# A change to a kernel

A Trainium2 kernel in Tile for eight cores. Each change is traced through the code before it is run; then its result is given, and at the end why.

## The inputs

From the reference program:

~~~python
kernel_name = 'mk_flamingo_gated_d1_seqx_r4_38a899'
~~~

The reference program's inputs, by name, type and shape, before any split over the cores:

~~~text
x: bfloat16 [8, 256, 256]
ctx_512: bfloat16 [8, 256, 128]
g_xattn: bfloat16 [1]
g_ffn: bfloat16 [1]
L0_xattn_Wq: bfloat16 [256, 256]
L0_xattn_bq: bfloat16 [256]
L0_xattn_Wk: bfloat16 [128, 256]
L0_xattn_bk: bfloat16 [256]
L0_xattn_Wv: bfloat16 [128, 256]
L0_xattn_bv: bfloat16 [256]
L0_xattn_Wo: bfloat16 [256, 256]
L0_xattn_bo: bfloat16 [256]
L0_ffn_w1: bfloat16 [8, 256, 704]
L0_ffn_w3: bfloat16 [8, 256, 704]
L0_ffn_w2: bfloat16 [8, 704, 256]
~~~

## The kernel

This version passes the check below.

~~~python
from concourse import bass, mybir
from concourse.libnrt import ArmIdentity, get_dma_mask_from_physical
BF = mybir.dt.bfloat16
F32 = mybir.dt.float32
ALU = mybir.AluOpType
ACT = mybir.ActivationFunctionType
AX = mybir.AxisListType
GROUPS = [list(range(8))]
EIGHT = ("core_a", "core_b", "hbm")
PLACE = {a.logical: a.pa for a in (ArmIdentity(k, n=128) for k in range(128))}
LIMIT = 78.0
EPS_ROOTS = (0.050537109375, 0.00244140625)
def split_mask(mask, n):
    engines = [k for k in range(16) if mask >> k & 1]
    return [sum(1 << k for k in engines[i::n]) for i in range(n)]
def input_shard_spec():
    return {
        "x": (EIGHT, None, None),
        "ctx_512": (EIGHT, None, None),
        "L0_ffn_w1": (EIGHT, None, None),
        "L0_ffn_w3": (EIGHT, None, None),
        "L0_ffn_w2": (EIGHT, None, None),
    }
def kernel(tc, ins, outs):
    nc = tc.nc
    with (
        tc.sbuf_pool(name="const", bufs=1) as cp,
        tc.sbuf_pool(name="work", bufs=2) as wp,
        tc.sbuf_pool(name="pt", bufs=8) as ptp,
        tc.psum_pool(name="ps_s", bufs=2) as pss,
        tc.psum_pool(name="ps_m", bufs=4) as psm,
    ):
        with tc.manual_schedule():
            body(tc, nc, ins, outs[0], cp, wp, ptp, pss, psm)
def body(tc, nc, ins, out, cp, wp, ptp, pss, psm):
    xcr = cp.tile([128, 2, 257], BF, name="xcr")
    rsr = cp.tile([128, 2], F32, name="rsr")
    every = cp.tile([128, 2, 8, 256], BF, name="every")
    safe_all = cp.tile([16, 8, 4], BF, name="safe_all")
    xcr_x = cp.tile([128, 2, 257], BF, name="xcr_x")
    rsr_x = cp.tile([128, 2], F32, name="rsr_x")
    every_x = cp.tile([128, 2, 8, 256], BF, name="every_x")
    brow = cp.tile([128, 2, 16, 32], BF, name="brow")
    nc.vector.memset(brow[:], 0.0)
    ones = cp.tile([128, 256], BF, name="ones")
    nc.vector.memset(ones[:], 1.0)
    zeros = cp.tile([128, 272], BF, name="zeros")
    nc.vector.memset(zeros[:], 0.0)
    wk_pad = cp.tile([128, 16, 32], BF, name="wk_pad")
    nc.vector.memset(wk_pad[:, :, 16:32], 0.0)
    wq_pad = cp.tile([128, 2, 16, 32], BF, name="wq_pad")
    nc.vector.memset(wq_pad[:, :, :, 16:32], 0.0)
    member = cp.tile([128, 4], BF, name="member")
    nc.vector.memset(member[:], 0.0)
    for j in range(4):
        nc.vector.memset(member[32 * j:32 * j + 32, j:j + 1], 1.0)
    bv_row = cp.tile([128, 256], BF, name="bv_row")
    nc.vector.memset(bv_row[:], 0.0)
    wo = cp.tile([128, 3, 256], BF, name="wo")
    nc.vector.memset(wo[:, 2, :], 0.0)
    wo_c = cp.tile([128, 3, 259], BF, name="wo_c")
    nc.vector.memset(wo_c[:, :, 0:2], 0.0)
    wo_sum = cp.tile([128, 3], F32, name="wo_sum")
    wo_mean = cp.tile([128, 3], F32, name="wo_mean")
    xm = cp.tile([128, 2, 259], BF, name="xm")
    for k, root in enumerate(EPS_ROOTS):
        nc.gpsimd.memset(xm[:, :, k:k + 1], root)
    v_aug = cp.tile([128, 2, 16, 17], BF, name="v_aug")
    nc.vector.memset(v_aug[:, :, :, 16:17], 1.0)
    x_sb = cp.tile([128, 2, 256], BF, name="x_sb")
    x_in = ins["x"][0, :, :].rearrange("(p t) d -> t p d", t=2)
    nc.sync.dma_start(out=x_sb[:, 0, :], in_=x_in[0])
    ctx_sb = cp.tile([128, 2, 128], BF, name="ctx_sb")
    nc.scalar.dma_start(out=ctx_sb[:], in_=ins["ctx_512"][0, :, :].rearrange("(p k) c -> p k c", k=2))
    wk_sb = cp.tile([128, 256], BF, name="wk_sb")
    nc.sync.dma_start(out=wk_sb[:], in_=ins["L0_xattn_Wk"][:, :])
    wq_sb = cp.tile([128, 2, 256], BF, name="wq_sb")
    nc.scalar.dma_start(out=wq_sb[:], in_=ins["L0_xattn_Wq"][:, :].rearrange("(k p) c -> p k c", p=128))
    nc.scalar.preload_act_table(ACT.Exp)
    nc.sync.dma_start(out=x_sb[:, 1, :], in_=x_in[1])
    g_sb = cp.tile([128, 2], BF, name="g_sb")
    nc.sync.dma_start(out=g_sb[:, 0:1], in_=ins["g_xattn"][:].unsqueeze(0).partition_broadcast(128))
    nc.sync.dma_start(out=g_sb[:, 1:2], in_=ins["g_ffn"][:].unsqueeze(0).partition_broadcast(128))
    wv_sb = cp.tile([128, 256], BF, name="wv_sb")
    nc.sync.dma_start(out=wv_sb[:], in_=ins["L0_xattn_Wv"][:, :])
    nc.sync.dma_start(out=bv_row[0:1, :], in_=ins["L0_xattn_bv"][:].unsqueeze(0))
    nc.sync.dma_start(out=wo[0:1, 2, :], in_=ins["L0_xattn_bo"][:].unsqueeze(0))
    for k in range(2):
        nc.sync.dma_start(out=wo[:, k, :], in_=ins["L0_xattn_Wo"][k * 128:k * 128 + 128, :])
    w1_sb = cp.tile([128, 2, 768], BF, name="w1_sb")
    w3_sb = cp.tile([128, 2, 768], BF, name="w3_sb")
    w2_sb = cp.tile([128, 6, 256], BF, name="w2_sb")
    nc.sync.dma_start(out=w1_sb[:, :, 0:704], in_=ins["L0_ffn_w1"][0, :, :].rearrange("(k p) f -> p k f", p=128))
    for k in range(2):
        nc.sync.dma_start(out=w3_sb[:, k, 0:704], in_=ins["L0_ffn_w3"][0, k * 128:k * 128 + 128, :])
    nc.sync.dma_start(out=w2_sb[:, 0:5, :], in_=ins["L0_ffn_w2"][0, 0:640, :].rearrange("(k p) f -> p k f", p=128))
    nc.sync.dma_start(out=w2_sb[0:64, 5, :], in_=ins["L0_ffn_w2"][0, 640:704, :])
    mhalf = cp.tile([128, 1], F32, name="mhalf")
    nc.gpsimd.memset(mhalf[:], -0.5)
    for i, b in ((1, "L0_xattn_bk"), (0, "L0_xattn_bq")):
        nc.gpsimd.dma_start(out=brow[0:1, i, :, 0:16], in_=ins[b][:].unsqueeze(0).rearrange("o (h i) -> o h i", i=16))
    ident = cp.tile([128, 128], BF, name="ident")
    nc.gpsimd.affine_select(
        out=ident[:], in_=ones[:, 0:128], compare_op=ALU.is_equal, fill=0.0, base=0,
        pattern=[[-1, 128]], channel_multiplier=1,
    )
    tg = cp.tile([128, 2], F32, name="tg")
    warm = psm.tile([128, 256], F32, name="warm", tag="m")
    def warm_up(n):
        for _ in range(n):
            nc.tensor.matmul(warm[:], lhsT=ones[:, 0:128], rhs=ones[:], start=True, stop=True)
    def turn(src, dst, evac, wide=False):
        n = src.shape[1] // 128
        if wide:
            ps = pss.tile([128, 2048], BF, name="ps_t", tag="s")[:, 0:n * 128].rearrange("p (k c) -> p k c", k=n)
        else:
            ps = psm.tile([128, n, 128], BF, name="ps_t", tag="m")
        for k in range(n):
            nc.tensor.transpose(ps[:, k, :], src[:, k * 128:(k + 1) * 128], ident[:])
        evac(out=dst, in_=ps[:, :, :])
    def power(rs):
        nc.gpsimd.tensor_tensor(out=rs[:], in0=rs[:], in1=mhalf[:], op=ALU.pow)
    def rstd(var, name, eps, engine=nc.gpsimd):
        rs = wp.tile([128, 1], F32, name=name)
        engine.tensor_scalar(out=rs[:], in0=var, scalar1=eps, scalar2=None, op0=ALU.add)
        power(rs)
        return rs
    ctxT = cp.tile([128, 2, 128], BF, name="ctxT")
    kT = cp.tile([128, 4, 256], BF, name="kT")
    km = cp.tile([128, 4], F32, name="km")
    km4 = cp.tile([128, 4, 4], BF, name="km4")
    qTs = [cp.tile([128, 4, 128], BF, name=f"qT{t}") for t in range(2)]
    safes = [cp.tile([128, 1], F32, name=f"safe{g}") for g in range(4)]
    mvs = [cp.tile([128, 2], F32, name=f"mv{t}") for t in range(2)]
    xnTs = [cp.tile([128, 2, 128], BF, name=f"xnT{t}") for t in range(2)]
    wk_l = wk_pad[:].rearrange("p h i -> p (h i)")
    wq_l = wq_pad[:].rearrange("p k h i -> p k (h i)")
    b_l = brow[:].rearrange("p b h i -> p b (h i)")
    V, A = nc.vector.tensor_copy, nc.scalar.copy
    def stats(t):
        st = wp.tile([128, 6], F32, name="st")
        nc.vector.bn_stats(out=st[:], in_=x_sb[:, t, :])
        nc.vector.bn_aggr(out=mvs[t][:], in_=st[:])
    def normed(t, rs, engine=nc.vector):
        xn = wp.tile([128, 256], BF, name="xn")
        engine.tensor_scalar(out=xn[:], in0=x_sb[:, t, :], scalar1=mvs[t][:, 0:1], scalar2=rs[:], op0=ALU.subtract, op1=ALU.mult)
        return xn
    def bias(ps, b, c, n):
        nc.tensor.matmul(ps, lhsT=b_l[:, b, c * 128:(c + 1) * 128], rhs=ones[:, 0:n], start=True, stop=False)
    def idle(ps, n):
        for _ in range(n):
            nc.tensor.matmul(ps, lhsT=zeros[:, 0:128], rhs=ones[:, 0:ps.shape[1]], start=False, stop=False)
    def key(ps, c):
        nc.tensor.matmul(ps, lhsT=wk_l[:, c * 128:(c + 1) * 128], rhs=ctxT[:], start=False, stop=True)
    def query(ps, t, c):
        for k in range(2):
            nc.tensor.matmul(ps, lhsT=wq_l[:, k, c * 128:(c + 1) * 128], rhs=xnTs[t][:, k, :], start=False, stop=(k == 1))
    def bound_keys(c, n, src):
        nc.vector.tensor_reduce(out=km[:, c:c + n], in_=src, axis=AX.X, op=ALU.max, apply_absolute_value=True)
        nc.gpsimd.tensor_tensor(
            out=km4[:, c:c + n, :], in0=km[:, c:c + n].unsqueeze(2).to_broadcast([128, n, 4]),
            in1=member[:].unsqueeze(1).to_broadcast([128, n, 4]), op=ALU.mult,
        )
    def largest(qm, src):
        nc.vector.tensor_reduce(out=qm, in_=src, axis=AX.X, op=ALU.max, apply_absolute_value=True)
    def bound(c2, qm, b_ps):
        for cc in range(2):
            nc.tensor.matmul(
                b_ps[:, 4 * cc:4 * cc + 4], lhsT=qm[:, cc:cc + 1].to_broadcast([128, 128]), rhs=km4[:, 2 * c2 + cc, :],
                start=True, stop=True,
            )
    def judge(g, b_ps, limit):
        ok = wp.tile([128, 8], F32, name="ok")
        nc.vector.tensor_scalar(
            out=ok[:], in0=b_ps, scalar1=limit, scalar2=None, op0=ALU.is_le, op1=ALU.min, accum_out=safes[g][:],
        )
    def rest(ps, n):
        for _ in range(n):
            nc.tensor.matmul(ps, lhsT=zeros[:, 0:128], rhs=zeros[:, 0:ps.free_size()], start=True, stop=True)
    def queries(t, c2):
        ps = psm.tile([128, 264], F32, name="q_ps", tag="m")
        for cc in range(2):
            q = ps[:, cc * 128:cc * 128 + 128]
            bias(q, 0, c2 * 2 + cc, 128)
            query(q, t, c2 * 2 + cc)
        return ps
    def largest_queries(ps):
        qm = wp.tile([128, 2], BF, name="qm")
        largest(qm[:], ps[:, 0:256].rearrange("p (c q) -> p c q", c=2))
        return qm
    def judge_queries(t, c2, ps):
        judge(2 * t + c2, ps[:, 256:264], 4.0 * LIMIT)
    def keep_queries(t, c2, ps, scale=1.0, engine=nc.vector):
        engine.tensor_scalar(
            out=qTs[t][:, c2 * 2:c2 * 2 + 2, :], in0=ps[:, 0:256].rearrange("p (c q) -> p c q", c=2),
            scalar1=scale, scalar2=0.25, op0=ALU.mult, op1=ALU.mult,
        )
    def value_tile():
        return psm.tile([128, 2, 256], F32, name="ps_v", tag="m")
    def values(ps, k):
        nc.tensor.matmul(ps[:, k, :], lhsT=ctxT[:, k, :], rhs=wv_sb[:], start=True, stop=False)
        nc.tensor.matmul(ps[:, k, :], lhsT=ones[:, 0:128], rhs=bv_row[:], start=False, stop=True)
    def keep_values(ps, k):
        nc.vector.tensor_copy(out=v_aug[:, k, :, 0:16], in_=ps[:, k, :].rearrange("p (h i) -> p h i", i=16))
    pts = {}
    o_pss = {}
    ycs = {}
    oTs = {}
    rls = {}
    def scores_in(n, shift=None, between=None):
        t, c2, jp = n // 4, n // 2 % 2, n % 2
        s_ps = pss.tile([128, 2, 2, 2, 128], F32, name="s_ps", tag="s")
        if shift is not None:
            for jj in range(2):
                j = jp * 2 + jj
                for cc in range(2):
                    nc.tensor.matmul(
                        s_ps[:, jj, cc, :, :], lhsT=minus[32 * j:32 * j + 16, :],
                        rhs=shift[32 * j:32 * j + 16, c2 * 2 + cc, :].unsqueeze(1).to_broadcast([16, 2, 128]),
                        start=(cc == 0), stop=False,
                    )
        for cc in range(2):
            if between is not None and cc == 1:
                between()
            for kc in range(2):
                for jj in range(2):
                    j, c = jp * 2 + jj, c2 * 2 + cc
                    nc.tensor.matmul(
                        s_ps[:, jj, cc, kc, :],
                        lhsT=kT[32 * j:32 * j + 16, c, kc * 128:(kc + 1) * 128],
                        rhs=qTs[t][32 * j:32 * j + 16, c, :],
                        start=(shift is None), stop=(shift is None or (cc == 1 and kc == 1)),
                    )
        return s_ps
    def scores_out(n, s_ps, shift=None):
        t, c2 = n // 4, n // 2 % 2
        pt = ptp.tile([128, 2, 2, 2, 128], BF, name="pt")
        if n < 4 and shift is None:
            nc.scalar.activation(out=pt[:], in_=s_ps[:], func=ACT.Exp, scale=safes[n // 2][:])
        else:
            nc.scalar.activation(out=pt[:], in_=s_ps[:], func=ACT.Exp)
        pts[n] = pt
    def scores(n, shift=None):
        scores_out(n, scores_in(n, shift), shift)
    def open_sum(t, c2):
        o_pss[t, c2] = psm.tile([128, 8, 17], F32, name="o_ps", tag="m")[:, :, :]
    def start_sum(t, c2, extra=0):
        if (t, c2) not in o_pss:
            open_sum(t, c2)
        for k in range(1 + extra):
            nc.tensor.matmul(o_pss[t, c2], lhsT=zeros[:, 0:128], rhs=zeros[:, 0:136], start=(k == 0), stop=False)
    def weighted(n, extra=0):
        t, c2, jp = n // 4, n // 2 % 2, n % 2
        o_ps = o_pss[t, c2]
        for _ in range(extra):
            nc.tensor.matmul(o_ps, lhsT=zeros[:, 0:128], rhs=zeros[:, 0:136], start=False, stop=False)
        for jj in range(2):
            for cc in range(2):
                h = cc * 4 + jp * 2 + jj
                for kc in range(2):
                    nc.tensor.matmul(
                        o_ps[:, h, :], lhsT=pts[n][:, jj, cc, kc, :], rhs=v_aug[:, kc, c2 * 8 + h, :],
                        start=False, stop=(jp == 1 and jj == 1 and cc == 1 and kc == 1),
                    )
    ons = {}
    def reciprocals(t, c2):
        if c2 == 0:
            oTs[t] = wp.tile([128, 2, 128], BF, name="oT")
            ons[t] = wp.tile([128, 16, 16], BF, name="on")
        rls[t, c2] = wp.tile([128, 8], F32, name="rl")
        nc.vector.reciprocal(out=rls[t, c2][:], in_=o_pss[t, c2][:, :, 16])
    def divide(t, c2):
        nc.vector.tensor_tensor(
            out=ons[t][:, c2 * 8:c2 * 8 + 8, :], in0=o_pss[t, c2][:, :, 0:16],
            in1=rls[t, c2][:].unsqueeze(2).to_broadcast([128, 8, 16]), op=ALU.mult,
        )
    def turn_o(t, c0, n, wide=False):
        turn(ons[t][:].rearrange("p h i -> p (h i)")[:, c0 * 128:(c0 + n) * 128], oTs[t][:, c0:c0 + n, :], V, wide)
    def turn_half(t, c2, back=None):
        if back is None:
            back = pss.tile([128, 2048], BF, name="back_ps", tag="s")[:, 0:128]
        nc.tensor.transpose(back, ons[t][:, c2 * 8:c2 * 8 + 8, :].rearrange("p h i -> p (h i)"), ident[:])
        nc.vector.tensor_copy(out=oTs[t][:, c2, :], in_=back)
    def sum_wo(k, n):
        nc.vector.tensor_reduce(out=wo_sum[:, k:k + n], in_=wo[:, k:k + n, :], axis=AX.X, op=ALU.add)
    def average_wo(k, n, engine):
        engine.tensor_scalar(
            out=wo_mean[:, k:k + n], in0=wo_sum[:, k:k + n], scalar1=1.0 / 256.0, scalar2=None, op0=ALU.mult,
        )
    def centre_wo(k, engine=nc.vector):
        engine.tensor_scalar(
            out=wo_c[:, k, 2:258], in0=wo[:, k, :], scalar1=wo_mean[:, k:k + 1], scalar2=tg[:, 0:1],
            op0=ALU.subtract, op1=ALU.mult,
        )
    def centred_bias(t):
        ycs[t] = psm.tile([128, 259], F32, name="yc_ps", tag="m")
        nc.tensor.matmul(ycs[t][:], lhsT=ident[:], rhs=xm[:, t, :], start=True, stop=False)
        nc.tensor.matmul(ycs[t][:], lhsT=ones[:, 0:128], rhs=wo_c[:, 2, :], start=False, stop=False)
    def centred(t, c2):
        nc.tensor.matmul(ycs[t][:], lhsT=oTs[t][:, c2, :], rhs=wo_c[:, c2, :], start=False, stop=(c2 == 1))
    def send(src, to, sem):
        return cc_.remote_dma_broadcast_einops(to, src, remote_sem=sem, rearrange="R (S i) d -> S (R i) d")
    def send_xc(t, to, sem):
        xc = wp.tile([128, 257], BF, name="xc")
        nc.scalar.copy(out=xc[:], in_=ycs[t][:, 2:259])
        return send(xc[:], to[:, t, :], sem), xc
    def add_mean(xcm):
        x2 = wp.tile([128, 256], BF, name="x2")
        nc.vector.tensor_tensor(out=x2[:], in0=xcm[:, 0:256], in1=xcm[:, 256:257].to_broadcast([128, 256]), op=ALU.add)
        return x2[:]
    def squares(t):
        sq = wp.tile([128, 258], BF, name="sq")
        rs = wp.tile([128, 1], F32, name="rsf")
        nc.scalar.activation(out=sq[:], in_=ycs[t][:, 0:258], func=ACT.Square, scale=1.0 / 16.0, accum_out=rs[:])
        return rs
    def gate(rs):
        scal = wp.tile([128, 1], F32, name="scal")
        nc.vector.tensor_tensor(out=scal[:], in0=rs, in1=tg[:, 1:2], op=ALU.mult)
        return scal
    def ffn_up(ps, w, xT, lo, hi):
        for f in range(lo, hi):
            for k in range(2):
                nc.tensor.matmul(
                    ps(f), lhsT=w[:, k, f * 128:f * 128 + 128], rhs=xT[:, k, :], start=(k == 0), stop=(k == 1),
                )
    def wide_ps():
        p = pss.tile([128, 1024], F32, name="u_ps", tag="s")
        return lambda f, n=1: p[:, f * 128:(f + n) * 128]
    def part_ps(f0, n0):
        p = psm.tile([128, n0 * 128], F32, name="g_ps", tag="m")
        return lambda f, n=1: p[:, (f - f0) * 128:(f - f0 + n) * 128]
    def turn_ps():
        return psm.tile([128, 2, 128], BF, name="turn_ps", tag="m")
    def ffn_norm(xc, rs):
        xs = wp.tile([128, 256], BF, name="xs")
        nc.vector.tensor_scalar(out=xs[:], in0=xc[:, 0:256], scalar1=rs, scalar2=None, op0=ALU.mult)
        return xs
    def ffn_turn(xs, evac, name):
        ps = turn_ps()
        xT = wp.tile([128, 2, 128], BF, name=name)
        for k in range(2):
            nc.tensor.transpose(ps[:, k, :], xs[:, k * 128:k * 128 + 128], ident[:])
        evac(out=xT[:], in_=ps[:])
        return xT
    def ffn_keep(u_sb, u, f, n, evac):
        evac(out=u_sb[:, f:f + n, :].rearrange("p f c -> p (f c)"), in_=u(f, n))
    def ffn_silu(g, f, n=2):
        sg = wp.tile([128, n * 128], BF, name=f"sg{n}", bufs=4 // n + 1)
        nc.scalar.activation(out=sg[:], in_=g(f, n), func=ACT.Silu)
        return sg
    def ffn_act(hT, sg, u, f, n=2):
        nc.vector.tensor_tensor(out=hT[:, f:f + n, :].rearrange("p f c -> p (f c)"), in0=sg[:], in1=u, op=ALU.mult)
    def ffn_down(f_ps, hT, lo, hi):
        for f in range(lo, hi):
            nc.tensor.matmul(f_ps, lhsT=hT[:, f, :], rhs=w2_sb[:, f, :], start=(f == 0), stop=(f == 5))
    def ffn_out(x2, f_ps, scal):
        res = wp.tile([128, 256], BF, name="res")
        nc.vector.scalar_tensor_tensor(out=res[:], in0=f_ps, scalar=scal[:], in1=x2, op0=ALU.mult, op1=ALU.add)
        return res
    out_t = out[:, :, :].rearrange("b (p t) d -> t p b d", t=2)
    def keep_own(t, res, queue):
        queue.dma_start(out=out_t[t][0:16].rearrange("i b d -> b i d"), in_=res[:])
    def send_home(t, res, sems):
        for arm in tc.SwitchCoreId([mybir.EngineType.Pool, mybir.EngineType.SP], n=128):
            me = arm.logical % 8
            first = arm.logical - me
            home = PLACE[first]
            assert all(PLACE[first + r].die_id == home.die_id for r in range(4))
            if me > 0:
                sem = sems[0] if me < 4 else sems[-1]
                cc_.remote_dma_fused([
                    bass.RemoteDMATransfer(
                        dma_engine_mask=mask,
                        srcs=[res[b * 16:(b + 1) * 16, :]],
                        dsts=[bass.Dst(every[me * 16:(me + 1) * 16, t, b, :], rid=arm.pa.rid, pnc=home.pnc, write_sem=sem.sem)],
                    )
                    for b, mask in enumerate(split_mask(get_dma_mask_from_physical(arm.pa.phys, home.phys), 8))
                ])
            else:
                for sem, lo, hi, stores in (
                    (sems[0], 1, 4, ((1, 4),)), (sems[1], 4, 8, ((4, 6), (6, 8))),
                ):
                    cc_.wait_inc(sem, sum(
                        get_dma_mask_from_physical(PLACE[first + r].phys, home.phys).bit_count() for r in range(lo, hi)
                    ), acquire=[every[lo * 16:hi * 16, t, :, :]])
                    for a, b in stores:
                        nc.sync.dma_start(out=out_t[t][a * 16:b * 16], in_=every[a * 16:b * 16, t, :, :])
    warm_up(8)
    stats(0)
    rs0 = rstd(mvs[0][:, 1:2], "rs", 1e-5, nc.vector)
    turn(ctx_sb[:].rearrange("p k c -> p (k c)"), ctxT[:], A)
    nc.vector.tensor_copy(out=wk_pad[:, :, 0:16], in_=wk_sb[:].rearrange("p (h i) -> p h i", i=16))
    k0 = [pss.tile([128, 1024], F32, name="k0_ps", tag="s") for c in range(2)]
    for c in range(2):
        bias(k0[c][:, 0:256], 1, c, 256)
    nc.gpsimd.tensor_copy(out=wq_pad[:, :, :, 0:16], in_=wq_sb[:].rearrange("p k (h i) -> p k h i", i=16))
    for c in range(2):
        key(k0[c][:, 0:256], c)
        nc.scalar.copy(out=kT[:, c, :], in_=k0[c][:, 0:256])
    xn0 = normed(0, rs0)
    stats(1)
    rs1 = rstd(mvs[1][:, 1:2], "rs", 1e-5)
    turn(xn0[:], xnTs[0][:], V)
    q00 = [psm.tile([128, 128], F32, name="q00_ps", tag="m") for c in range(2)]
    twin = psm.tile([128, 264], F32, name="twin_ps", tag="m")
    bias(twin[:, 0:128], 0, 0, 128)
    for c in range(2):
        bias(q00[c][:], 0, c, 128)
    query(twin[:, 0:128], 0, 0)
    bias(twin[:, 128:256], 0, 1, 128)
    query(twin[:, 128:256], 0, 1)
    for c in range(2):
        query(q00[c][:], 0, c)
    bound_keys(0, 2, kT[:, 0:2, :])
    qm00 = largest_queries(twin)
    nc.scalar.activation(out=tg[:], in_=g_sb[:], func=ACT.Tanh)
    for c in range(2):
        nc.scalar.mul(out=qTs[0][:, c, :], in_=q00[c][:], mul=0.25)
    with tc.collective(replica_groups=GROUPS, shared_outs=[xcr[:], rsr[:], every[:], safe_all[:]], sems=9) as cc_:
        k1 = psm.tile([128, 2, 256], F32, name="k1_ps", tag="m")
        for c in range(2):
            bias(k1[:, c, :], 1, c + 2, 256)
            key(k1[:, c, :], c + 2)
        nc.scalar.copy(out=kT[:, 2:4, :], in_=k1[:])
        bound(0, qm00, twin[:, 256:264])
        s0 = scores_in(0)
        xn1 = normed(1, rs1)
        judge(0, twin[:, 256:264], 4.0 * LIMIT)
        scores_out(0, s0)
        turn(xn1[:], xnTs[1][:], V)
        q01 = queries(0, 1)
        scores(1)
        bound_keys(2, 2, kT[:, 2:4, :])
        keep_queries(0, 1, q01)
        qm01 = largest_queries(q01)
        q10 = queries(1, 0)
        qm10 = largest_queries(q10)
        s2 = scores_in(2)
        bound(1, qm01, q01[:, 256:264])
        judge_queries(0, 1, q01)
        scores_out(2, s2)
        v_ps = value_tile()
        values(v_ps, 0)
        bound(0, qm10, q10[:, 256:264])
        judge_queries(1, 0, q10)
        keep_queries(1, 0, q10, safes[2][:])
        values(v_ps, 1)
        for k in range(2):
            keep_values(v_ps, k)
        for t in range(2):
            nc.gpsimd.tensor_scalar(out=xm[:, t, 2:258], in0=x_sb[:, t, :], scalar1=mvs[t][:, 0:1], scalar2=None, op0=ALU.subtract)
            nc.gpsimd.tensor_copy(out=xm[:, t, 258:259], in_=mvs[t][:, 0:1])
        nc.gpsimd.memset(w2_sb[64:128, 5, :], 0.0)
        for w in (w1_sb, w3_sb):
            nc.gpsimd.memset(w[:, :, 704:768], 0.0)
        scores(3)
        open_sum(0, 0)
        q11 = queries(1, 1)
        qm11 = largest_queries(q11)
        sum_wo(0, 2)
        average_wo(0, 2, nc.gpsimd)
        centre_wo(0, nc.gpsimd)
        rest(o_pss[0, 0], 4)
        scores(4)
        start_sum(0, 0, 2)
        weighted(0)
        bound(1, qm11, q11[:, 256:264])
        judge_queries(1, 1, q11)
        keep_queries(1, 1, q11, safes[3][:])
        sum_wo(2, 1)
        scores(5)
        weighted(1)
        start_sum(0, 1)
        weighted(2)
        reciprocals(0, 0)
        average_wo(2, 1, nc.vector)
        divide(0, 0)
        centre_wo(2)
        scores(6)
        weighted(3)
        back = psm.tile([128, 2, 128], BF, name="ps_t", tag="m")
        reciprocals(0, 1)
        divide(0, 1)
        turn_half(0, 0, back[:, 0, :])
        centre_wo(1)
        scores(7)
        nc.gpsimd.tensor_tensor(
            out=wo_c[:, :, 258], in0=wo_mean[:], in1=tg[:, 0:1].to_broadcast([128, 3]), op=ALU.mult,
        )
        safe4 = cp.tile([128, 4], BF, name="safe4")
        for g in range(4):
            nc.gpsimd.tensor_copy(out=safe4[:, g:g + 1], in_=safes[g][:])
        isafe = cc_.remote_dma_broadcast_einops(safe_all[:], safe4[0:16, :], remote_sem=cc_.sems[2], repeat="R p f -> S p R f")
        centred_bias(0)
        turn_half(0, 1, back[:, 1, :])
        centred(0, 0)
        start_sum(1, 0)
        weighted(4)
        start_sum(1, 1)
        centred(0, 1)
        weighted(5)
        reciprocals(1, 0)
        divide(1, 0)
        weighted(6)
        weighted(7)
        ia, xcA = send_xc(0, xcr, cc_.sems[0])
        rsA = squares(0)
        power(rsA)
        ra = send(rsA[:], rsr[:, 0:1], cc_.sems[7])
        reciprocals(1, 1)
        divide(1, 1)
        centred_bias(1)
        idle(ycs[1][:, 0:128], 1)
        turn_half(1, 0)
        nc.scalar.preload_act_table(ACT.Silu)
        turn_half(1, 1)
        cc_.wait_inc(cc_.sems[0], ia, acquire=[xcr[:, 0, :]])
        xTA = ffn_turn(xcr[:, 0, :], V, "xT")
        centred(1, 0)
        centred(1, 1)
        cc_.wait_inc(cc_.sems[7], ra, acquire=[rsr[:, 0:1]])
        xsA = ffn_norm(xcr[:, 0, :], rsr[:, 0:1])
        ja, xcB = send_xc(1, xcr, cc_.sems[1])
        rsB = squares(1)
        power(rsB)
        rb = send(rsB[:], rsr[:, 1:2], cc_.sems[8])
        cc_.wait_inc(cc_.sems[2], isafe, acquire=[safe_all[:]])
        unsafe = cp.tile([1, 1], mybir.dt.int32, name="unsafe")
        least = cp.tile([1, 1], F32, name="least")
        nc.vector.tensor_reduce(out=least[:], in_=safe_all[0:1, :, :].rearrange("p r f -> p (r f)"), axis=AX.X, op=ALU.min)
        nc.vector.tensor_scalar(out=unsafe[:], in0=least[:], scalar1=0.5, scalar2=None, op0=ALU.is_lt)
        uA, uB = wide_ps(), wide_ps()
        ffn_up(uA, w3_sb, xTA, 0, 3)
        xsTA = ffn_turn(xsA[:], V, "xsT")
        ffn_up(uA, w3_sb, xTA, 3, 6)
        gA = {f: part_ps(f, 2) for f in (0, 2, 4)}
        sgA, sgB = {}, {}
        hTA = wp.tile([128, 6, 128], BF, name="hT")
        hTB = wp.tile([128, 6, 128], BF, name="hT")
        for f in (0, 2, 4):
            ffn_up(gA[f], w1_sb, xsTA, f, f + 2)
            sgA[f] = ffn_silu(gA[f], f)
            if f == 0:
                cc_.wait_inc(cc_.sems[1], ja, acquire=[xcr[:, 1, :]])
                xTB = ffn_turn(xcr[:, 1, :], V, "xT")
        cc_.wait_inc(cc_.sems[8], rb, acquire=[rsr[:, 1:2]])
        xsB = ffn_norm(xcr[:, 1, :], rsr[:, 1:2])
        fA = psm.tile([128, 256], F32, name="f_ps", tag="m")[:]
        ffn_up(uB, w3_sb, xTB, 0, 4)
        xsTB = ffn_turn(xsB[:], A, "xsT")
        ffn_up(uB, w3_sb, xTB, 4, 6)
        for f in (0, 2):
            ffn_act(hTA, sgA[f], uA(f, 2), f)
        u_sb = wp.tile([128, 6, 128], BF, name="u_sb")
        for f in (0, 2):
            ffn_keep(u_sb, uB, f, 2, A)
        ffn_act(hTA, sgA[4], uA(4, 2), 4)
        x2A, x2B = (add_mean(xcr[:, t, :]) for t in range(2))
        scalA, scalB = gate(rsr[:, 0:1]), gate(rsr[:, 1:2])
        gB = {f: part_ps(f, 2) for f in (0, 2)}
        gB4 = wide_ps()
        ffn_down(fA, hTA, 0, 3)
        ffn_up(gB[0], w1_sb, xsTB, 0, 2)
        sgB[0] = ffn_silu(gB[0], 0)
        ffn_keep(u_sb, uB, 4, 2, A)
        keptB = lambda f, n: u_sb[:, f:f + n, :].rearrange("p f c -> p (f c)")
        ffn_act(hTB, sgB[0], keptB(0, 2), 0)
        ffn_up(gB[2], w1_sb, xsTB, 2, 4)
        ffn_down(fA, hTA, 3, 6)
        sgB[2] = ffn_silu(gB[2], 2)
        ffn_up(lambda f: gB4(f - 4), w1_sb, xsTB, 4, 6)
        for f in (4, 5):
            sgB[f] = ffn_silu(gB4, f - 4, 1)
        for sent in (xcA, xcB, rsA, rsB, safe4):
            nc.gpsimd.memset(sent[0:1, 0:1], 0.0)
        resA = ffn_out(x2A, fA, scalA)
        keep_own(0, resA, nc.sync)
        send_home(0, resA, cc_.sems[3:5])
        fB = wide_ps()(0, 2)
        for f, n in ((0, 2), (2, 2), (4, 1), (5, 1)):
            if f > 0:
                ffn_act(hTB, sgB[f], keptB(f, n), f, n)
            ffn_down(fB, hTB, f, f + n)
        resB = ffn_out(x2B, fB, scalB)
        send_home(1, resB, cc_.sems[5:7])
        keep_own(1, resB, nc.gpsimd)
    _, (flag,) = nc.values_load_multi_w_load_instructions(
        unsafe[:],
        engines=[mybir.EngineType.PE, mybir.EngineType.Activation, mybir.EngineType.DVE, mybir.EngineType.Pool, mybir.EngineType.SP],
        min_val=0, max_val=1,
    )
    with tc.If(flag > 0):
        with tc.collective(replica_groups=GROUPS, shared_outs=[xcr_x[:], rsr_x[:], every_x[:]], sems=4) as cc_:
            minus = cp.tile([128, 128], BF, name="minus")
            nc.vector.memset(minus[:], -1.0)
            for c2 in range(2):
                keep_queries(1, c2, queries(1, c2))
            incs = []
            for t in range(2):
                mrep = wp.tile([128, 2, 2, 2, 2, 32], BF, name="mrep")
                nc.vector.memset(mrep[:], 0.0)
                for c2 in range(2):
                    for jp in range(2):
                        s_ps = pss.tile([128, 2, 2, 256], F32, name="sq_ps", tag="s")
                        for jj in range(2):
                            j = jp * 2 + jj
                            for cc in range(2):
                                nc.tensor.matmul(
                                    s_ps[:, jj, cc, :], lhsT=qTs[t][32 * j:32 * j + 16, c2 * 2 + cc, :],
                                    rhs=kT[32 * j:32 * j + 16, c2 * 2 + cc, :], start=True, stop=True,
                                )
                        m = wp.tile([128, 2, 2], F32, name="m")
                        nc.vector.tensor_reduce(out=m[:], in_=s_ps[:], axis=AX.X, op=ALU.max)
                        for cc in range(2):
                            nc.vector.tensor_scalar(
                                out=mrep[:, c2, cc, jp, :, 0:16], in0=m[:, :, cc].unsqueeze(2).to_broadcast([128, 2, 16]),
                                scalar1=1.0 / 16.0, scalar2=None, op0=ALU.mult,
                            )
                mT = wp.tile([128, 4, 128], BF, name="mT")
                turn(mrep[:].rearrange("p a b c d i -> p (a b c d i)"), mT[:], V)
                for c2 in range(2):
                    open_sum(t, c2)
                for n in range(4 * t, 4 * t + 4):
                    scores(n, mT)
                    if n % 2 == 0:
                        start_sum(t, n // 2 % 2)
                    weighted(n)
                for c2 in range(2):
                    reciprocals(t, c2)
                    divide(t, c2)
                turn_o(t, 0, 2)
                centred_bias(t)
                for c2 in range(2):
                    centred(t, c2)
                inc = send_xc(t, xcr_x, cc_.sems[t])[0]
                rs = squares(t)
                power(rs)
                incs.append(inc + send(rs[:], rsr_x[:, t:t + 1], cc_.sems[t]))
            for t in range(2):
                cc_.wait_inc(cc_.sems[t], incs[t], acquire=[xcr_x[:, t, :], rsr_x[:, t:t + 1]])
                scal = gate(rsr_x[:, t:t + 1])
                xT = ffn_turn(xcr_x[:, t, :], V, "xT")
                xsT = ffn_turn(ffn_norm(xcr_x[:, t, :], rsr_x[:, t:t + 1])[:], V, "xsT")
                hT = wp.tile([128, 6, 128], BF, name="hT")
                f_ps = psm.tile([128, 256], F32, name="f_ps", tag="m")[:]
                g, u = wide_ps(), wide_ps()
                ffn_up(g, w1_sb, xsT, 0, 6)
                ffn_up(u, w3_sb, xT, 0, 6)
                for f in (0, 2, 4):
                    ffn_act(hT, ffn_silu(g, f), u(f, 2), f)
                    ffn_down(f_ps, hT, f, f + 2)
                res = ffn_out(add_mean(xcr_x[:, t, :]), f_ps, scal)
                inc = cc_.remote_dma_broadcast_einops(
                    every_x[:, t, :, :], res[:], remote_sem=cc_.sems[2 + t], repeat="R (b i) d -> S (R i) b d", sizes={"b": 8},
                )
                cc_.wait_inc(cc_.sems[2 + t], inc, acquire=[every_x[:, t, :, :]])
                nc.scalar.dma_start(out=out_t[t], in_=every_x[:, t, :, :])
~~~

## The check

Each version is built for the chip and then run in the instruction-level simulator with its race detector on. The run must end, and the outputs must be finite and agree with the reference within bounds. A version can fail by a data race, a semaphore race, a deadlock, NaN or inf, wrong values, a read of memory that it has not written, or a refusal by the build. The simulator fills memory that was never written with NaN and refuses most reads of bytes that still belong to an earlier tile. Tile gives a tile its slot at its first write; tiles of one tag take their slots in the order in which the code first writes them, while other ready work may be reordered; a deadlock over slots is found when the kernel is built.

## Change 1, to the kernel above

~~~diff
--- before.py
+++ after.py
@@ -281,11 +281,11 @@
             back = pss.tile([128, 2048], BF, name="back_ps", tag="s")[:, 0:128]
         nc.tensor.transpose(back, ons[t][:, c2 * 8:c2 * 8 + 8, :].rearrange("p h i -> p (h i)"), ident[:])
         nc.vector.tensor_copy(out=oTs[t][:, c2, :], in_=back)
-    def sum_wo(k, n):
-        nc.vector.tensor_reduce(out=wo_sum[:, k:k + n], in_=wo[:, k:k + n, :], axis=AX.X, op=ALU.add)
-    def average_wo(k, n, engine):
-        engine.tensor_scalar(
-            out=wo_mean[:, k:k + n], in0=wo_sum[:, k:k + n], scalar1=1.0 / 256.0, scalar2=None, op0=ALU.mult,
+    def average_wo(k):
+        part = wp.tile([128, 256], BF, name="part")
+        nc.gpsimd.tensor_scalar(
+            out=part[:], in0=wo[:, k, :], scalar1=1.0 / 256.0, scalar2=0.0, op0=ALU.mult, op1=ALU.add,
+            accum_out=wo_mean[:, k:k + 1],
         )
     def centre_wo(k, engine=nc.vector):
         engine.tensor_scalar(
@@ -300,9 +300,9 @@
         nc.tensor.matmul(ycs[t][:], lhsT=oTs[t][:, c2, :], rhs=wo_c[:, c2, :], start=False, stop=(c2 == 1))
     def send(src, to, sem):
         return cc_.remote_dma_broadcast_einops(to, src, remote_sem=sem, rearrange="R (S i) d -> S (R i) d")
-    def send_xc(t, to, sem):
+    def send_xc(t, to, sem, evac):
         xc = wp.tile([128, 257], BF, name="xc")
-        nc.scalar.copy(out=xc[:], in_=ycs[t][:, 2:259])
+        evac(out=xc[:], in_=ycs[t][:, 2:259])
         return send(xc[:], to[:, t, :], sem), xc
     def add_mean(xcm):
         x2 = wp.tile([128, 256], BF, name="x2")
@@ -430,7 +430,12 @@
         turn(xn1[:], xnTs[1][:], V)
         q01 = queries(0, 1)
         scores(1)
+        for t in range(2):
+            nc.gpsimd.tensor_scalar(out=xm[:, t, 2:258], in0=x_sb[:, t, :], scalar1=mvs[t][:, 0:1], scalar2=None, op0=ALU.subtract)
+            nc.gpsimd.tensor_copy(out=xm[:, t, 258:259], in_=mvs[t][:, 0:1])
         bound_keys(2, 2, kT[:, 2:4, :])
+        for k in range(3):
+            average_wo(k)
         keep_queries(0, 1, q01)
         qm01 = largest_queries(q01)
         q10 = queries(1, 0)
@@ -447,9 +452,6 @@
         values(v_ps, 1)
         for k in range(2):
             keep_values(v_ps, k)
-        for t in range(2):
-            nc.gpsimd.tensor_scalar(out=xm[:, t, 2:258], in0=x_sb[:, t, :], scalar1=mvs[t][:, 0:1], scalar2=None, op0=ALU.subtract)
-            nc.gpsimd.tensor_copy(out=xm[:, t, 258:259], in_=mvs[t][:, 0:1])
         nc.gpsimd.memset(w2_sb[64:128, 5, :], 0.0)
         for w in (w1_sb, w3_sb):
             nc.gpsimd.memset(w[:, :, 704:768], 0.0)
@@ -457,33 +459,30 @@
         open_sum(0, 0)
         q11 = queries(1, 1)
         qm11 = largest_queries(q11)
-        sum_wo(0, 2)
-        average_wo(0, 2, nc.gpsimd)
-        centre_wo(0, nc.gpsimd)
+        for k in range(2):
+            centre_wo(k, nc.gpsimd)
         rest(o_pss[0, 0], 4)
         scores(4)
-        start_sum(0, 0, 2)
+        start_sum(0, 0)
         weighted(0)
         bound(1, qm11, q11[:, 256:264])
         judge_queries(1, 1, q11)
         keep_queries(1, 1, q11, safes[3][:])
-        sum_wo(2, 1)
+        weighted(1)
         scores(5)
-        weighted(1)
         start_sum(0, 1)
         weighted(2)
         reciprocals(0, 0)
-        average_wo(2, 1, nc.vector)
         divide(0, 0)
-        centre_wo(2)
+        weighted(3)
         scores(6)
-        weighted(3)
         back = psm.tile([128, 2, 128], BF, name="ps_t", tag="m")
         reciprocals(0, 1)
+        turn_half(0, 0, back[:, 0, :])
         divide(0, 1)
-        turn_half(0, 0, back[:, 0, :])
-        centre_wo(1)
-        scores(7)
+        centre_wo(2)
+        centred_bias(0)
+        scores_out(7, scores_in(7, None, lambda: turn_half(0, 1, back[:, 1, :])))
         nc.gpsimd.tensor_tensor(
             out=wo_c[:, :, 258], in0=wo_mean[:], in1=tg[:, 0:1].to_broadcast([128, 3]), op=ALU.mult,
         )
@@ -491,19 +490,17 @@
         for g in range(4):
             nc.gpsimd.tensor_copy(out=safe4[:, g:g + 1], in_=safes[g][:])
         isafe = cc_.remote_dma_broadcast_einops(safe_all[:], safe4[0:16, :], remote_sem=cc_.sems[2], repeat="R p f -> S p R f")
-        centred_bias(0)
-        turn_half(0, 1, back[:, 1, :])
-        centred(0, 0)
-        start_sum(1, 0)
+        for c2 in range(2):
+            centred(0, c2)
+        ia, xcA = send_xc(0, xcr, cc_.sems[0], V)
+        start_sum(1, 0, 1)
         weighted(4)
-        start_sum(1, 1)
-        centred(0, 1)
+        start_sum(1, 1, 1)
         weighted(5)
         reciprocals(1, 0)
         divide(1, 0)
         weighted(6)
         weighted(7)
-        ia, xcA = send_xc(0, xcr, cc_.sems[0])
         rsA = squares(0)
         power(rsA)
         ra = send(rsA[:], rsr[:, 0:1], cc_.sems[7])
@@ -520,7 +517,7 @@
         centred(1, 1)
         cc_.wait_inc(cc_.sems[7], ra, acquire=[rsr[:, 0:1]])
         xsA = ffn_norm(xcr[:, 0, :], rsr[:, 0:1])
-        ja, xcB = send_xc(1, xcr, cc_.sems[1])
+        ja, xcB = send_xc(1, xcr, cc_.sems[1], A)
         rsB = squares(1)
         power(rsB)
         rb = send(rsB[:], rsr[:, 1:2], cc_.sems[8])
@@ -565,8 +562,8 @@
         ffn_keep(u_sb, uB, 4, 2, A)
         keptB = lambda f, n: u_sb[:, f:f + n, :].rearrange("p f c -> p (f c)")
         ffn_act(hTB, sgB[0], keptB(0, 2), 0)
+        ffn_down(fA, hTA, 3, 6)
         ffn_up(gB[2], w1_sb, xsTB, 2, 4)
-        ffn_down(fA, hTA, 3, 6)
         sgB[2] = ffn_silu(gB[2], 2)
         ffn_up(lambda f: gB4(f - 4), w1_sb, xsTB, 4, 6)
         for f in (4, 5):
@@ -632,7 +629,7 @@
                 centred_bias(t)
                 for c2 in range(2):
                     centred(t, c2)
-                inc = send_xc(t, xcr_x, cc_.sems[t])[0]
+                inc = send_xc(t, xcr_x, cc_.sems[t], A)[0]
                 rs = squares(t)
                 power(rs)
                 incs.append(inc + send(rs[:], rsr_x[:, t:t + 1], cc_.sems[t]))
~~~

### Trace

1. The hunks, in order.
 - Hunk 1 replaces `sum_wo` and `average_wo` with one GpSimd `tensor_scalar` per k. It writes a work tile `part` [128, 256] bf16 and, through `accum_out`, `wo_mean[:, k:k+1]`. `wo_sum` loses its users.
 - Hunk 2 gives `send_xc` an `evac` argument.
 - Hunk 3 moves the `xm` writes ahead of `bound_keys(2, 2, ...)` and adds `average_wo(k)` for k = 0, 1, 2 after it.
 - Hunk 4 removes the old `xm` block.
 - Hunk 5 reorders the middle: `centre_wo(0)` and `centre_wo(1)` on GpSimd, `start_sum(0, 0)` without extras, `weighted(1)` and `weighted(3)` earlier, `turn_half(0, 0)` before `divide(0, 1)`, `centre_wo(2)` and `centred_bias(0)` before scores 7, and `turn_half(0, 1)` inside scores 7. PSUM tags "m" (4 slots) and "s" (2).
 - Hunk 6 puts both `centred(0, c2)` and the send of xc for t = 0 before `start_sum(1, 0, 1)`. That evacuation goes to VectorE.
 - Hunk 7 passes `A` for t = 1.
 - Hunk 8 swaps `ffn_down(fA, hTA, 3, 6)` with `ffn_up(gB[2], ...)`.
 - Hunk 9 passes `A` in the fallback.

2. Hunk 1, values and legality. `part = wo * (1/256)`, with the accumulator adding 256 terms, gives the row mean. The kept `judge` uses the same form with `op1` as the reducing operator, on VectorE. `accum_out` is float32 here, so the sum is not kept in bf16. All operands are SBUF, which GpSimd can reach. Whether GpSimd accepts an accumulator output is not settled by the printed lines, and the Trainium skill does not say. This stays an open point and is not used as a finding.

3. Hunk 1, sources. `wo[:, 0:2, :]` comes from two DMAs. `wo[:, 2, :]` comes from the memset plus a row DMA on partition 0. All precede the read in the code. `wo_mean` columns 0, 1 and 2 are each written before `centre_wo(k)`. `part` has two slots and no reader, so its third use only waits for the first to finish. Closed.

4. Hunks 3 and 4. `xm[:, t, 2:258]` needs `x_sb` and `mvs[t]`. `stats(0)` and `stats(1)` ran before the collective opened. Columns 0 and 1 were set by the `EPS_ROOTS` loop, and column 258 by the `tensor_copy`. All 259 columns of `xm` are therefore written before `centred_bias`. Closed.

5. Hunk 5, sums and slots. `weighted(1)` reads `pts[1]` from `scores(1)`, and `weighted(3)` reads `pts[3]` from `scores(3)`; both come earlier. `start_sum(0, 0)` still issues its start matmul with k = 0, which opens the bank after `rest`.
 The "m" tiles are first written in the order q11, o(0,0), o(0,1), back, ycs[0], o(1,0), o(1,1), ycs[1]. ycs[0] takes over q11's slot, which ends at `judge_queries` and `keep_queries`. o(1,0) follows `divide(0, 0)`, o(1,1) follows `divide(0, 1)`, and ycs[1] follows the copy out of back's second half. Each release is earlier in the code, so there is no cycle.

6. Hunk 5, `turn_half`. Does `turn_half(0, 0, ...)` read anything that `divide(0, 1)` makes? It reads `ons[0][:, 0:8, :]`, written by `divide(0, 0)`. The second half reads heads 8 to 15 inside `scores_in(7, ...)`, at cc = 1, after `divide(0, 1)` in the code. The transposes share a bank with each other but not with `s_ps`, whose tile is in the other pool. No accumulation is open in `back`. Closed.

7. Hunk 5, `wo_c`. `centred_bias(0)` issues `rhs=wo_c[:, 2, :]`, the whole row of 259 columns. Who has written those columns at its new place?
 - Columns 0 and 1: `nc.vector.memset(wo_c[:, :, 0:2], 0.0)`.
 - Columns 2 to 257: `centre_wo(2)`, the line just above it.
 - Column 258: only `out=wo_c[:, :, 258], in0=wo_mean[:], in1=tg[:, 0:1]...` on GpSimd.
 The new code order is `centre_wo(2)`, `centred_bias(0)`, `scores_out(7, ...)`, and only then that GpSimd `tensor_tensor`. Before the change the GpSimd write came ahead of `centred_bias(0)`.

8. Could something else order the write first? Dependencies follow the order in which the code traces accesses. The matmul is traced first with no earlier writer of column 258. The GpSimd write becomes a later write of bytes already read, so it waits for the matmul rather than the reverse. `wo_c` is a single tile of the `const` pool and nothing else fills that column. The read therefore meets never-written bytes on every schedule, in all 128 partitions of `wo_c[:, 2, 258]`.

9. What follows from the read. If the read were let through, `ones[:, 0:128]` would multiply the NaN fill and `ycs[0][:, 258]` would be NaN. `send_xc` copies columns 2 to 258, so xc column 256 would carry it. `add_mean` adds `xcm[:, 256:257]` to all 256 columns of x2 for t = 0, and `resA` would go to the output. `squares` reads columns 0 to 257 only and is untouched. The later `centred(0, c2)` calls read `wo_c[:, 0:2, :]` after the GpSimd write, but adding to NaN does not mend it.

10. Hunk 6. The VectorE copy and the ScalarE `Square` both read the bank of `ycs[0]`. The Trainium skill's PSUM page says two engines reading one bank and quadrant together collide. Tile serializes same-bank accesses by two engines within one tensor, so this closes. `start_sum(1, c2, 1)` only adds zero matmuls.

11. Hunks 7 to 9. With `A` the copies are as before. `ffn_down(fA, hTA, 3, 6)` needs `hTA[:, 3:6]`, written by the f = 2 and f = 4 `ffn_act` calls, both earlier. `gB[2]` and `sgB[2]` keep their order. The fallback reads `wo_c` after the whole column exists. Closed.

12. Weighing. The read of `wo_c[:, 2, 258]` before its only write is certain on every schedule and is the first fault at run time. NaN in the output would follow only if the read were let through. A refusal of the GpSimd accumulator would come earlier, at build, but rests on nothing printed. The forecast is a failure by a read of memory that was never written.

Verdict before the run: it reads memory that it has not written, or goes out of bounds (chance of passing: 3 in 100).

### Result

The version was refused by the build.

~~~text
AssertionError: tensor_scalar on nc.gpsimd: accum_out (TensorScalarCacheReduce) is a Vector-engine-only form (neuron-cc: NCC_IBIR766); use nc.vector.tensor_scalar
~~~

## Trying a fix

The build refuses `tensor_scalar on nc.gpsimd` with `accum_out`, which the message calls a Vector-engine-only form, NCC_IBIR766. Change 1 brings it in with the new `average_wo`, called for k = 0, 1 and 2; it is the only GpSimd call with an accumulator. Step 2 left its legality open. The row mean must come from VectorE, so `average_wo` moves there in `judge`'s form: `scalar2=None`, with `op1` as the reducing operator. The fused average stays, and the unused tile `wo_sum` goes. A second fault, deciding steps 7 and 8, lies behind the refusal: `centred_bias(0)` reads `wo_c[:, 2, 258]` ahead of its only write. That GpSimd write therefore moves between `centre_wo(2)` and `centred_bias(0)`, which leaves the change's early bias matmul in place.

~~~diff
--- before.py
+++ after.py
@@ -61,5 +61,4 @@
     wo_c = cp.tile([128, 3, 259], BF, name="wo_c")
     nc.vector.memset(wo_c[:, :, 0:2], 0.0)
-    wo_sum = cp.tile([128, 3], F32, name="wo_sum")
     wo_mean = cp.tile([128, 3], F32, name="wo_mean")
     xm = cp.tile([128, 2, 259], BF, name="xm")
@@ -284,6 +283,6 @@
     def average_wo(k):
         part = wp.tile([128, 256], BF, name="part")
-        nc.gpsimd.tensor_scalar(
-            out=part[:], in0=wo[:, k, :], scalar1=1.0 / 256.0, scalar2=0.0, op0=ALU.mult, op1=ALU.add,
+        nc.vector.tensor_scalar(
+            out=part[:], in0=wo[:, k, :], scalar1=1.0 / 256.0, scalar2=None, op0=ALU.mult, op1=ALU.add,
             accum_out=wo_mean[:, k:k + 1],
         )
@@ -482,9 +481,9 @@
         divide(0, 1)
         centre_wo(2)
-        centred_bias(0)
-        scores_out(7, scores_in(7, None, lambda: turn_half(0, 1, back[:, 1, :])))
         nc.gpsimd.tensor_tensor(
             out=wo_c[:, :, 258], in0=wo_mean[:], in1=tg[:, 0:1].to_broadcast([128, 3]), op=ALU.mult,
         )
+        centred_bias(0)
+        scores_out(7, scores_in(7, None, lambda: turn_half(0, 1, back[:, 1, :])))
         safe4 = cp.tile([128, 4], BF, name="safe4")
         for g in range(4):
~~~

VectorE takes the accumulator form, as `judge` shows, and adding 256 scaled terms gives the mean. All 259 columns of `wo_c[:, 2, :]` now have writers before `centred_bias(0)`, and the moved write needs only `wo_mean` and `tg`, both made earlier. The "m" slots pass on without a cycle. The remaining risk is `op1=ALU.add` with no second scalar, which the kernel shows only with `min`, and a fault in the reordered sums that the build refusal hid. Chance of passing: 88 in 100.

The patched version passed the check.

The run confirms that the patched version, not run on a chip, builds and passes. The patch cures the refusal. It gives up the average on GpSimd, since VectorE's queue now carries those three instructions. That the row mean must come from VectorE was too strict: the message refuses on GpSimd only the `tensor_scalar` accumulator form. The kernel before the change summed with `nc.vector.tensor_reduce` and scaled `k` = 0 and 1 on GpSimd, and a split of that kind should also build. Moving the column 258 write and dropping `wo_sum` were not tested alone, so neither hunk is proven needed by a run.

## Why change 1 failed

The deciding rule comes from the build: a `tensor_scalar` with an accumulator output exists on the Vector engine only. The Trainium skill's advanced-details page lists a per-partition accumulator, for a fused tensor-scalar and reduce, among VectorE's details. Before the change the row sum was taken by `nc.vector.tensor_reduce`, and GpSimd only scaled a finished sum, so no GpSimd instruction asked for an accumulator.

On a chip. The build refuses this version, so no program exists and nothing reaches a chip.

The trace in hindsight. Step 2 met the deciding line and left it "not settled by the printed lines", and step 12 discounted a build refusal as resting on "nothing printed". The evidence leaned the other way. In the passing kernel `accum_out` appears only in `judge` on `nc.vector` and in `squares` on `nc.scalar.activation`, and the advanced-details page named above ties the fused form to VectorE. Step 2 noted that `judge` runs on VectorE, but the forecast gave that difference of engine no weight.

Steps 7 and 8 hold by the code order, but the build stopped before the read they describe could run. No run showed that fault or the NaN of step 9. The patched version writes column 258 ahead of `centred_bias(0)`, so it does not have the fault.

To carry over. When a change puts a `tensor_scalar` with `accum_out` on GpSimd, check that the engine has that form before tracing data flow: here the accumulator form is Vector-only, and the build refuses it before any ordering fault can show.
